# A change to a kernel

A Trainium2 kernel in raw Bass for eight cores. Each change is traced through the code before it is run; then its result is given, and at the end why.

## The inputs

From the reference program:

~~~python
kernel_name = 'mk_recurrent_d1_jaxref_r8_2e92ee'
~~~

The reference program's inputs, by name, type and shape, before any split over the cores:

~~~text
L0_attn_x: float32 [1, 1024, 512]
L0_attn_wq_a: float32 [192, 512]
L0_attn_q_norm_w: float32 [192]
L0_attn_wq_b: float32 [6144, 192]
L0_attn_wkv_a: float32 [128, 512]
L0_attn_kv_norm_w: float32 [64]
L0_attn_wkv_b: float32 [8192, 64]
L0_attn_wo: float32 [512, 4096]
L0_ffn_W_q: int32 [512, 512]
L0_ffn_scales: float32 [512, 32, 1]
L0_ffn_zeros: float32 [512, 32, 1]
L0_ffn_mask: int32 [512, 512]
L0_ffn_scale2: float32 [512, 1]
L0_ffn_bias: float32 [512]
~~~

## The kernel

This version passes the check below. Parts that the changes do not touch are left out, as marked.

~~~python
from contextlib import ExitStack
import numpy as np
import concourse.bass as bass
from concourse import mybir
ALU = mybir.AluOpType
ACT = mybir.ActivationFunctionType
AX = mybir.AxisListType
F32 = mybir.dt.float32
F32R = mybir.dt.float32r
F16 = mybir.dt.float16
I32 = mybir.dt.int32
NCORES = 8
P = 128
S, D = 1024, 512
NT, KT = S // P, D // P
NH, NOPE, ROPE, VD = 32, 128, 64, 128
QL, KL = 192, 64
QT = QL - P
HW = KL + ROPE
QROWS, KVROWS = NOPE + ROPE, NOPE + VD
NG, GS = 32, D // 32
LN_EPS, RMS_EPS = 1e-5, 1e-6
SCALE = float(np.float32(1.0) / np.sqrt(np.float32(QROWS)))
MASKED = -3.0e38
BANK = 512
RG = S // NT // NCORES
HPG = P // RG
NHG = NH // HPG
QUAD = 4
NQ = NH // QUAD
UNITS = NHG * NT
SHORTS, LONGS = [3, 0, 2, 1], [7, 4, 6, 5]
MIXED = [2, 4, 1, 7, 0, 6, 3, 5]
ATTEND = ([(hg, g) for hg in (0, 1) for g in SHORTS] + [(hg, g) for hg in (0, 1) for g in LONGS] +
          [(hg, g) for hg in (2, 3) for g in MIXED])
HEADS_OF = [hg for hg, _ in ATTEND]
GROUP = [g for _, g in ATTEND]
PAIR_HEADS = HEADS_OF[::2]
PAIRS_UNTIL = [max(k for k, of in enumerate(PAIR_HEADS) if of == hg) + 1 for hg in range(NHG)]
LONG = [g >= NT // 2 for g in GROUP]
CHUNKS_BEFORE = [sum(g // 4 + 1 for g in GROUP[:u]) for u in range(UNITS + 1)]
AHEAD = 3
def alike_before(u, back):
    alike = [v for v in range(u) if LONG[v] == LONG[u]]
    return alike[-back] if len(alike) >= back else None
PACK_MAIN, PACK_TAIL, PACK_K, PACK_PE = QUAD * P, QUAD * QT, QUAD * KL, 2 * QUAD * ROPE
PACK = PACK_MAIN + PACK_TAIL + PACK_K + PACK_PE
PAIR = 2
PACKS = 3
WO_OWN = 3
WO_RING = 10
O_RING = 4
Y_EARLY = (12, 13, 20)
LAST_Y = QUAD
EARLY_WORK = [("w", 0, 0), ("w", 1, 1), ("q", 0, 3), ("q", 1, 4), ("w", 2, 0), ("qt", 0, 1), ("qt", 1, 3), ("w", 3, 4),
              ("q", 2, 0), ("q", 3, 1)]
def schedule():
    before, after = [[] for _ in range(UNITS)], [[] for _ in range(UNITS)]
    slots = [
        (0, ("qt", 2, 0)), (0, ("qt", 3, 1)), (0, ("k", 4)), (1, ("w", 4, 0)), (1, ("k", 5)), (2, ("k", 6)), (3, ("q", 4, 1)),
        (3, ("k", 7)), (4, ("w", 5, 0)), (4, ("kt", 1)), (5, ("qt", 4, 1)), (6, ("q", 5, 0)), (7, ("w", 6, 1)), (8, ("qt", 5, 0)),
        (8, ("q", 6, 1)), (9, ("w", 7, 0)), (10, ("qt", 6, 1)), (10, ("q", 7, 0)), (11, ("qt", 7, 1)),
        (12, ("v", 0, 0)), (13, ("v", 1, 0)), (20, ("v", 2, 0)), (22, ("v", 3, 0)),
        (25, ("v", 4, 0)), (26, ("v", 5, 0)), (28, ("z", 0, 0)),
    ]
    for slot, item in slots:
        before[slot] += [item]
    y_slots = [14, 14, 16, 16, 17, 18, 18, 20, 22, 23, 23, 24, 24, 24, 24, 26, 26, 27, 28, 29, 30, 30, 31]
    for head, slot in enumerate(y_slots):
        (before if head in Y_EARLY else after)[slot] += [("y", head)]
    return before, after, y_slots
BEFORE, AFTER, Y_SLOTS = schedule()
def head_before(head):
    return head - WO_RING if head >= WO_RING else None
ROUND_HEADS, round_after = [[] for _ in range(UNITS + 1)], 0
for head in range(NH):
    before = head_before(head)
    free = 0 if before is None else Y_SLOTS[before] if before < len(Y_SLOTS) else UNITS
    round_after = max(round_after, min(UNITS, max(12 + head // 2, free + 1)))
    ROUND_HEADS[round_after].append(head)
GATE_FROM = 3
LAST_VALUES = [("v", NQ - 2, 0), ("v", NQ - 1, 2)]
BANKS = 5
BANK_USES = [[w for w in EARLY_WORK + [w for u in range(UNITS) for w in BEFORE[u] + AFTER[u] if len(w) == 3] + LAST_VALUES
              if w[2] == bank] for bank in range(BANKS)]
def f32(ap):
    return ap.bitcast(F32)
def swapped(ap):
    dims = " ".join("abc"[:len(ap.shape) - 2])
    return ap.rearrange(f"p {dims} (j e) -> p {dims} j e", e=2)[..., ::-1]
def build(nc, x, x_cols, x_own, wqa_t, wkv_a, own_tables, q_pack, wv_t, wo_t, w_int, w_mask, w_scale, w_zero,
          gate_rows, key_rope, own_mask, out):
    ctx = ExitStack()
    def sb(name, shape, dt=F32):
        return ctx.enter_context(nc.sbuf_tensor(name, shape, dt))
    def sem(name):
        return ctx.enter_context(nc.semaphore(name))
    ps_long = ctx.enter_context(nc.psum_tensor("ps_long", [P, 2 * BANK], F32))
    ps_short = ctx.enter_context(nc.psum_tensor("ps_short", [P, BANK], F32))
    ps_t = [ctx.enter_context(nc.psum_tensor(f"ps_t{i}", [P, BANK], F32)) for i in range(2)]
    ps_pv = ctx.enter_context(nc.psum_tensor("ps_pv", [P, BANK], F32))
    ps_gap = ctx.enter_context(nc.psum_tensor("ps_gap", [P, BANK], F32))
    ps_y = ctx.enter_context(nc.psum_tensor("ps_y", [P, BANK], F32))
    work_bank = [ps_gap, ps_y, ps_long[:, 0:BANK], ps_t[0], ps_t[1]]
    last_y = [w[:, 0:D // 2] for w in (ps_short, ps_long[:, BANK:2 * BANK])]
    ident = sb("ident", [P, P])
    causal = sb("causal", [P, S])
    rope_k = sb("rope_k", [P, 2, 2, NT // 2, ROPE])
    ln_eps, rms_eps = sb("ln_eps", [P, 1]), sb("rms_eps", [P, 1])
    rows_own = sb("rows_own", [P, 2 * ROPE + QL + KL])
    cos_q, sin_q = rows_own[:, 0:ROPE], rows_own[:, ROPE:2 * ROPE]
    qw_row, kvw_row = rows_own[:, 2 * ROPE:2 * ROPE + QL], rows_own[:, 2 * ROPE + QL:2 * ROPE + QL + KL]
    gate_pair = rope_k[:, :, :, :, :].rearrange("p h s t c -> p h (s t c)")
    scale2_row, bias_row = gate_pair[:, 0, :], gate_pair[:, 1, :]
    x_t = sb("x_t", [P, NT, D])
    w_gate = x_t[:, 0:KT, :]
    gate_mask = x_t[:, KT:2 * KT, :]
    w_gate_int, mask_int = w_gate.bitcast(I32), gate_mask.bitcast(I32)
    own = sb("own", [P, D])
    own_t = sb("own_t", [P, KT, P])
    gate = sb("gate", [P, D])
    k_hi, k_lo = sb("k_hi", [P, S], F32R), sb("k_lo", [P, S], F32R)
    v_parts = sb("v_parts", [P, NT, 2 * KL], F16)
    qn = sb("qn", [P, QL + QT])
    qn_hi, qn_lo = sb("qn_hi", [P, 2, P], F32R), sb("qn_lo", [P, 2, P], F32R)
    pack = [sb(f"pack{i}", [P, PACK]) for i in range(PACKS)]
    b_hi = [sb(f"b_hi{i}", [P, 2, QUAD, HW], F32R) for i in range(2)]
    b_lo = [sb(f"b_lo{i}", [P, QUAD, HW], F32R) for i in range(2)]
    q_row = [sb(f"q_row{i}", [P, QUAD, HW]) for i in range(2)]
    rot_a, rot_b = sb("rot_a", [P, QUAD, ROPE]), sb("rot_b", [P, QUAD, ROPE])
    turn_a, turn_b = sb("turn_a", [P, QUAD, ROPE]), sb("turn_b", [P, QUAD, ROPE])
    q_hi = [sb(f"q_hi{i}", [P, NT, HPG, RG], F32R) for i in range(NHG)]
    q_lo = [sb(f"q_lo{i}", [P, NT, HPG, RG], F32R) for i in range(NHG)]
    sm_long = [sb(f"sm_long{i}", [P, S]) for i in range(2)]
    sm_short = [sb(f"sm_short{i}", [P, BANK]) for i in range(2)]
    p_long = [sb(f"p_long{i}", [P, S]) for i in range(2)]
    p_short = [sb(f"p_short{i}", [P, BANK]) for i in range(2)]
    pt_hi_long = [sb(f"pt_hi_long{i}", [P, S], F16) for i in range(2)]
    pt_lo_long = [sb(f"pt_lo_long{i}", [P, S], F16) for i in range(2)]
    pt_hi_short = [sb(f"pt_hi_short{i}", [P, BANK], F16) for i in range(2)]
    pt_lo_short = [sb(f"pt_lo_short{i}", [P, BANK], F16) for i in range(2)]
    row_min, row_sum, row_rcp = sb("row_min", [P, UNITS]), sb("row_sum", [P, UNITS]), sb("row_rcp", [P, UNITS])
    o_row = [sb(f"o_row{i}", [P, 2 * KL]) for i in range(O_RING)]
    o_t = [sb(f"o_t{i}", [P, NT, HPG, RG]) for i in range(2)]
    wv = [sb(f"wv{i}", [P, HPG, VD]) for i in range(2)]
    oh_hi, oh_lo = sb("oh_hi", [P, HPG, P], F32R), sb("oh_lo", [P, HPG, P], F32R)
    wo_raw = [sb(f"wo_raw{i}", [P, QUAD, D]) for i in range(2)]
    wo_hi = [sb(f"wo_hi{i}", [P, D], F32R) for i in range(WO_OWN)]
    wo_lo = [sb(f"wo_lo{i}", [P, D], F32R) for i in range(WO_OWN)]
    wo_places = [(wo_hi[i][:, :], wo_lo[i][:, :]) for i in range(WO_OWN)]
    for w in b_hi:
        halves = w[:, :, :, :].rearrange("p s h c -> p s (h c)")
        wo_places += [(halves[:, 0, :], halves[:, 1, :])]
    wo_places += [tuple(w[:, :, :].rearrange("p h c -> p (h c)") for w in b_lo)]
    for hg in range(2):
        for w in (q_hi[hg], q_lo[hg]):
            flat = w[:, :, :, :].rearrange("p t h r -> p (t h r)")
            wo_places += [(flat[:, 0:D], flat[:, D:2 * D])]
    def wo_parts(head):
        return wo_places[head % WO_RING]
    gate_scale, gate_zero = wo_raw
    wqa = sm_long[0][:, 0:KT * QL].rearrange("p (k c) -> p k c", k=KT)
    k_rows = sm_long[1][:, :].rearrange("p (t c) -> p t c", t=NT)
    wkva = sm_short[0]
    wkva_c = gate[:, :].rearrange("p (k c) -> p k c", k=KT)
    x_rows = [w[:, i * HPG // 2:(i + 1) * HPG // 2, :].rearrange("p h c -> p (h c)") for w in wv for i in range(2)]
    x_rows += [wo_raw[0][:, i, :] for i in range(NT // 2)]
    own_n = p_short[0]
    result = p_short[0]
    squares, key_raw = [w[:, D:D + 4 * ROPE].rearrange("p (t c) -> p t c", t=4) for w in p_long]
    kv = [ps_long[:, j * BANK:(j + 1) * BANK].rearrange("p (t c) -> p t c", t=4) for j in range(2)]
    key_bank = [ps_short, ps_long[:, 0:BANK]]
    junk = sb("junk", [P, QL])
    wkva_stat, wkva_mv = sb("wkva_stat", [P, 6]), sb("wkva_mv", [P, 2])
    own_stat, own_mv = sb("own_stat", [P, 6]), sb("own_mv", [P, 2])
    own_rstd, own_rms = sb("own_rstd", [P, 1]), sb("own_rms", [P, 1])
    k_stat, k_mv = sb("k_stat", [P, NT, 6]), sb("k_mv", [P, NT, 2])
    k_scale, k_sq = sb("k_scale", [P, 2, NT]), sb("k_sq", [P, NT])
    act_warm = sb("act_warm", [P, 1])
    own_in, wqa_in, wkva_in, rows_in, mask_in = [sem(n) for n in ("own_in", "wqa_in", "wkva_in", "rows_in", "mask_in")]
    key_rope_in = [sem(f"key_rope_in{i}") for i in range(2)]
    x_in, x_t_in = [[sem(f"{name}{i}") for i in range(NT)] for name in ("x_in", "x_t_in")]
    pack_in = [sem(f"pack_in{i}") for i in range(PACKS)]
    wv_in = [sem(f"wv_in{i}") for i in range(2)]
    wo_in = [sem(f"wo_in{i}") for i in range(2)]
    gate_in, gate_rows_in = sem("gate_in"), sem("gate_rows_in")
    ident_ready, eps_ready, causal_ready = sem("ident_ready"), sem("eps_ready"), sem("causal_ready")
    own_step, own_std, own_n_ready, own_t_ready, own_t_taken = [sem(n) for n in (
        "own_step", "own_std", "own_n_ready", "own_t_ready", "own_t_taken")]
    qa_ready, qa_std, qa_step, qn_ready, qn_t_ready, qn_hi_ready, qn_done = [sem(n) for n in (
        "qa_ready", "qa_std", "qa_step", "qn_ready", "qn_t_ready", "qn_hi_ready", "qn_done")]
    wkva_step, wkva_t_ready, wkva_ready = sem("wkva_step"), sem("wkva_t_ready"), sem("wkva_ready")
    k_stats, k_mv_ready, squares_ready, k_sq_ready, k_sum_ready, k_scale_std, k_scale_ready = [sem(n) for n in (
        "k_stats", "k_mv_ready", "squares_ready", "k_sq_ready", "k_sum_ready", "k_scale_std", "k_scale_ready")]
    kv_ready = sem("kv_ready")
    key_raw_ready, key_rot, key_turned, key_lat_ready, k_rows_ready, k_t_ready, k_hi_ready, k_done = [sem(n) for n in (
        "key_raw_ready", "key_rot", "key_turned", "key_lat_ready", "k_rows_ready", "k_t_ready", "k_hi_ready", "k_done")]
    v_hi_ready, v_ready = sem("v_hi_ready"), sem("v_ready")
    qw_ready, qw_hi, qw_done, pe_hi, pe_lo = [sem(n) for n in ("qw_ready", "qw_hi", "qw_done", "pe_hi", "pe_lo")]
    qp_ready, qp_taken, q_rot, q_rows, qt_ready, qt_hi, qt_done = [sem(n) for n in (
        "qp_ready", "qp_taken", "q_rot", "q_rows", "qt_ready", "qt_hi", "qt_done")]
    scores_ready, masked_ready, probs_ready, rcp_ready = [sem(n) for n in ("scores_ready", "masked_ready", "probs_ready", "rcp_ready")]
    pt_ready, pt_hi, pt_done, pv_ready, o_taken = [sem(n) for n in ("pt_ready", "pt_hi", "pt_done", "pv_ready", "o_taken")]
    ot_ready, ot_taken, vp_ready, oh_hi_ready, oh_done = [sem(n) for n in ("ot_ready", "ot_taken", "vp_ready", "oh_hi_ready", "oh_done")]
    turn_ready, second_rows = sem("turn_ready"), sem("second_rows")
    wo_hi_ready, wo_done, y_ready = sem("wo_hi_ready"), sem("wo_done"), sem("y_ready")
    mask_ready, zero_taken, scaled, deq_done = sem("mask_ready"), sem("zero_taken"), sem("scaled"), sem("deq_done")
    z_ready, z_taken, z_biased, gate_ready = sem("z_ready"), sem("z_taken"), sem("z_biased"), sem("gate_ready")
    gated, own_added, result_ready, out_done = sem("gated"), sem("own_added"), sem("result_ready"), sem("out_done")
    def unit_buffers(u):
        b = sum(LONG[v] == LONG[u] for v in range(u)) % 2
        if LONG[u]:
            return ps_long, sm_long[b], p_long[b], pt_hi_long[b], pt_lo_long[b]
        return ps_short, sm_short[b], p_short[b], pt_hi_short[b], pt_lo_short[b]
    def by_group(k):
        return sorted((2 * k, 2 * k + 1), key=lambda u: GROUP[u])
    def by_row(i, tiles):
        return k_scale[:, i, tiles].unsqueeze(2).to_broadcast([P, 4, KL])
    def half_columns(half):
        return slice(half * D // 2, (half + 1) * D // 2)
    def score_start(g):
        return P if g == 4 else 0
    def wait_taken(eng, item):
        kind, j, _ = item
        if kind == "w":
            eng.wait_ge(qw_done, j + 1)
        elif kind == "q":
            eng.wait_ge(qp_taken, j + 1)
        elif kind == "qt":
            eng.wait_ge(qt_done, j + 1)
        elif kind == "v":
            eng.wait_ge(oh_done, j + 1)
        else:
            eng.wait_ge(z_taken, 1)
    def wait_bank_free(eng, item):
        uses = BANK_USES[item[2]]
        at = uses.index(item)
        if at > 0:
            wait_taken(eng, uses[at - 1])
        elif item[2] == 1:
            eng.wait_ge(wkva_ready, 1)
        elif item[2] == 2:
            eng.wait_ge(masked_ready, UNITS)
    def by_quad(table):
        return table.unsqueeze(1).to_broadcast([P, QUAD, ROPE])
    def pairs(w):
        return w.rearrange("p h (j e) -> p h j e", e=2)
    def wait_pack(eng, j):
        eng.wait_ge(pack_in[j % PACKS], 16 * (j // PACKS + 1))
    def wait_rope_lows(eng, j):
        eng.wait_ge(pe_lo, 2 * (j + 1))
    def wait_rows(eng, j):
        if j % 2:
            eng.wait_ge(second_rows, j // 2 + 1)
        else:
            eng.wait_ge(q_rows, j // 2 + 1)
    def pack_parts(j):
        w, tail, keys, rope = pack[j % PACKS], PACK_MAIN, PACK_MAIN + PACK_TAIL, PACK - PACK_PE
        return w[:, 0:tail], w[:, tail:keys], w[:, keys:rope], w[:, rope:PACK].rearrange("p (s h c) -> p s h c", s=2, h=QUAD)
    def tail_rows(w, odd):
        halves = [w[rows, 1, :, :].rearrange("p (q o) c -> p q o c", o=PAIR)[:, :, odd, :] for rows in (slice(0, QT), slice(QT, P))]
        return halves[::-1] if odd else halves
    def rope_tails(j):
        return pack_parts(j)[3][QT:P, 1], b_hi[j % 2][QT:P, 1, :, KL:HW]
    def tail_products(bank, odd):
        at = work_bank[bank][odd * QT:(odd + 1) * QT, QUAD * KL:2 * QUAD * KL]
        return at.rearrange("p (q o c) -> p q o c", q=QUAD // PAIR, o=PAIR)[:, :, odd, :]
    block = ctx.enter_context(nc.Block())
    @block.sync
    def _(sp):
        def load_pack(j):
            if j >= PACKS:
                sp.wait_ge(qw_ready, j - PACKS + 1)
                wait_rope_lows(sp, j - PACKS)
            sp.dma_start(pack[j % PACKS][:, :], q_pack[j]).then_inc(pack_in[j % PACKS], 16)
        def load_wv(hg):
            if hg < 2:
                sp.wait_ge(k_stats, NT // 2)
            else:
                sp.wait_ge(vp_ready, 2 * (hg - 1))
            sp.dma_start(wv[hg % 2][:, :, :], wv_t[hg]).then_inc(wv_in[hg % 2], 16)
        def load_wo(q):
            if q < 2:
                sp.wait_ge(deq_done, KT)
            else:
                sp.wait_ge(wo_done, QUAD * (q - 1))
            sp.dma_start(wo_raw[q % 2][:, :, :], wo_t[q]).then_inc(wo_in[q % 2], 16)
        def load_own():
            sp.dma_start(own[:, :], x_own).then_inc(own_in, 16)
        def load_key_weights():
            sp.dma_start(wkva[:, :], wkv_a).then_inc(wkva_in, 16)
        def load_query_weights():
            sp.dma_start(wqa, wqa_t).then_inc(wqa_in, 16)
        def load_own_tables():
            sp.dma_start(rows_own[:, :], own_tables).then_inc(rows_in, 16)
        def load_own_mask():
            sp.dma_start(causal[:, S - P:S], own_mask).then_inc(mask_in, 16)
        def load_key_rope(half):
            sp.dma_start(rope_k[:, half, :, :, :], key_rope[half]).then_inc(key_rope_in[half], 16)
        def load_x(i):
            sp.dma_start(x_rows[i], x[i * P:(i + 1) * P, :]).then_inc(x_in[i], 16)
        def load_x_t(i):
            sp.dma_start(x_t[:, i, :], x_cols[i]).then_inc(x_t_in[i], 16)
        load_own()
        load_key_weights()
        load_pack(0)
        load_x_t(0)
        load_query_weights()
        load_x_t(1)
        load_own_tables()
        load_pack(1)
        load_x_t(2)
        load_x_t(3)
        for i in range(4):
            load_x(i)
        load_key_rope(0)
        load_own_mask()
        load_pack(2)
        load_pack(3)
        for i in range(4, NT):
            load_x_t(i)
            load_x(i)
        load_key_rope(1)
        load_pack(4)
        load_pack(5)
        load_wv(0)
        load_pack(6)
        load_pack(7)
        sp.wait_ge(k_stats, NT)
        sp.dma_start(gate_scale[:, :, :], w_scale).then_inc(gate_in, 16)
        sp.dma_start(gate_zero[:, :, :], w_zero).then_inc(gate_in, 16)
        sp.wait_ge(kv_ready, NT)
        sp.dma_start(w_gate_int, w_int).then_inc(gate_in, 16)
        sp.dma_start(mask_int, w_mask).then_inc(gate_in, 16)
        sp.wait_ge(k_rows_ready, 4)
        sp.dma_start(gate_pair, gate_rows).then_inc(gate_rows_in, 16)
        load_wv(1)
        load_wo(0)
        load_wo(1)
        load_wo(2)
        load_wo(3)
        load_wv(2)
        load_wo(4)
        load_wo(5)
        load_wv(3)
        load_wo(6)
        load_wo(7)
        for half in range(2):
            cols = half_columns(half)
            sp.wait_ge(result_ready, half + 1)
            sp.dma_start(out[:, cols], result[:, cols]).then_inc(out_done, 16)
        sp.wait_ge(out_done, 32)
    @block.tensor
    def _(pe):
        def split_product(dst, a_hi, a_lo, w_hi, w_lo, first=True, last=True):
            pe.matmul(dst, a_hi, w_hi, start=first, stop=False)
            pe.matmul(dst, a_hi, w_lo, start=False, stop=False)
            return pe.matmul(dst, a_lo, w_hi, start=False, stop=last)
        def query_weights(j, bank):
            dst = work_bank[bank]
            main, tail, wk, _ = pack_parts(j)
            wait_pack(pe, j)
            for h in range(QUAD):
                keys = slice(h * KL, (h + 1) * KL)
                pe.matmul(dst[:, keys], main[:, h * P:(h + 1) * P], wk[:, keys], start=True, stop=True)
            for pair in range(QUAD // PAIR):
                both = slice(pair * PAIR * KL, (pair + 1) * PAIR * KL)
                mm = pe.matmul(dst[:, QUAD * KL + pair * P:QUAD * KL + (pair + 1) * P], tail[:, both], wk[:, both],
                               start=True, stop=True)
            mm.then_inc(qw_ready, 1)
        def queries(j, bank):
            pe.wait_ge(qw_done, j + 1)
            wait_rope_lows(pe, j)
            if j == 0:
                pe.wait_ge(qn_done, 1)
            dst = work_bank[bank][:, :]
            flat = lambda w: w.rearrange("p h c -> p (h c)")
            hi, lo, tail = flat(b_hi[j % 2][:, 0, :, :]), flat(b_lo[j % 2][:, :, :]), flat(b_hi[j % 2][:, 1, :, :])
            pe.matmul(dst, qn_hi[:, 0, :], hi, start=True, stop=False)
            pe.matmul(dst, qn_hi[:, 0, :], lo, start=False, stop=False)
            pe.matmul(dst, qn_lo[:, 0, :], hi, start=False, stop=False)
            pe.matmul(dst, qn_hi[:, 1, :], tail, start=False, stop=False)
            pe.matmul(dst, qn_lo[:, 1, :], tail, start=False, stop=True).then_inc(qp_ready, 1)
        def query_transposes(j, bank):
            wait_rows(pe, j)
            for h in range(QUAD):
                mm = pe.transpose(work_bank[bank][:, h * P:(h + 1) * P], q_row[j % 2][:, h, :], ident[:, :])
            mm.then_inc(qt_ready, 1)
        def value_products(j, bank):
            hg, half = j // 2, j % 2
            pe.wait_ge(ot_taken, PAIRS_UNTIL[hg])
            pe.wait_ge(wv_in[hg % 2], 16 * (hg // 2 + 1))
            for i in range(QUAD):
                h = half * QUAD + i
                mm = pe.matmul(work_bank[bank][:, i * P:(i + 1) * P], wv[hg % 2][:, h, :], o_t[hg % 2][:, :, h, :],
                               start=True, stop=True)
            mm.then_inc(vp_ready, 1)
        def gate_product(bank):
            pe.wait_ge(deq_done, KT)
            for k in range(KT):
                mm = pe.matmul(work_bank[bank][:, :], own_t[:, k, :], w_gate[:, k, :], start=k == 0, stop=k == KT - 1)
            mm.then_inc(z_ready, 1)
        def attended_transposes(k):
            pe.wait_ge(o_taken, 2 * k + 2)
            for i, u in enumerate(by_group(k)):
                mm = pe.transpose(ps_pv[:, i * P:(i + 1) * P], o_row[u % O_RING][:, :], ident[:, :])
            mm.then_inc(ot_ready, 1)
        def output_product(head, dst=None, cols=slice(0, D)):
            if head % QUAD == 0:
                pe.wait_ge(oh_done, head // QUAD + 1)
            if head % PAIR == 0:
                pe.wait_ge(wo_done, head + PAIR)
            if head == 0:
                wait_taken(pe, [w for w in BANK_USES[1]][-1])
            h, (w_hi, w_lo) = head % HPG, wo_parts(head)
            split_product(ps_y[:, :] if dst is None else dst, oh_hi[:, h, :], oh_lo[:, h, :], w_hi[:, cols], w_lo[:, cols],
                          first=head in (0, NH - LAST_Y), last=head in (NH - LAST_Y - 1, NH - 1)).then_inc(y_ready, 1)
        def work(item):
            if len(item) == 3:
                wait_bank_free(pe, item)
            if item[0] == "k":
                key_product(item[1])
            elif item[0] == "kt":
                key_transposes(item[1])
            elif item[0] == "w":
                query_weights(item[1], item[2])
            elif item[0] == "q":
                queries(item[1], item[2])
            elif item[0] == "qt":
                query_transposes(item[1], item[2])
            elif item[0] == "v":
                value_products(item[1], item[2])
            elif item[0] == "z":
                gate_product(item[2])
            else:
                output_product(item[1])
        def scores(u):
            hg, g = ATTEND[u]
            if u == HEADS_OF.index(hg):
                pe.wait_ge(qt_done, 2 * hg + 2)
            if u == 0:
                pe.wait_ge(k_done, 1)
            if u == LONG.index(True):
                pe.wait_ge(k_done, 2)
            if (v := alike_before(u, 1)) is not None:
                pe.wait_ge(masked_ready, v + 1)
            dst, width, start = unit_buffers(u)[0], (g + 1) * P, score_start(g)
            rows = lambda w: w[hg][:, g, :, :].rearrange("p h r -> p (h r)")
            for c in range(0, start + width, BANK):
                at, end = max(c, start), max(min(c + BANK, start + width), c + 2 * P)
                keys = slice(at - start, end - start)
                mm = split_product(dst[:, at:end], rows(q_hi), rows(q_lo), k_hi[:, keys], k_lo[:, keys])
            mm.then_inc(scores_ready, 1)
        def prob_transposes(u):
            g, probs = GROUP[u], unit_buffers(u)[2]
            pe.wait_ge(probs_ready, u + 1)
            for c in range(g // 4 + 1):
                k = CHUNKS_BEFORE[u] + c
                if k >= 2:
                    pe.wait_ge(pt_done, k - 1)
                else:
                    wait_taken(pe, BANK_USES[3 + k][-1])
                for b in range(4 * c, min(4 * c + 4, g + 1)):
                    mm = pe.transpose(ps_t[k % 2][:, (b % 4) * P:(b % 4 + 1) * P], probs[:, b * P:(b + 1) * P], ident[:, :])
                mm.then_inc(pt_ready, 1)
        def weighted_latents(u):
            g = GROUP[u]
            hi, lo = unit_buffers(u)[3:5]
            if u % 2:
                pe.wait_ge(o_taken, u)
            elif u >= 2:
                pe.wait_ge(ot_taken, u // 2)
            for b in range(g + 1):
                if b % 4 == 0:
                    pe.wait_ge(pt_done, CHUNKS_BEFORE[u] + b // 4 + 1)
                blk = slice(b * P, (b + 1) * P)
                pe.matmul(ps_pv[:, 0:2 * KL], hi[:, blk], v_parts[:, b, :], start=b == 0, stop=False)
                mm = pe.matmul(ps_pv[:, 0:KL], lo[:, blk], v_parts[:, b, 0:KL], start=False, stop=b == g)
            mm.then_inc(pv_ready, 1)
        def key_product(i):
            pe.wait_ge(x_t_in[i], 16)
            if i == 0:
                pe.wait_ge(wkva_ready, 1)
            for k in range(KT):
                mm = pe.matmul(kv[i // 4][:, i % 4, :], x_t[:, i, k * P:(k + 1) * P], wkva_c[:, k, :], start=k == 0, stop=k == KT - 1)
            mm.then_inc(kv_ready, 1)
        def key_transposes(half):
            pe.wait_ge(k_rows_ready, 2 * half + 2)
            for t in range(4):
                mm = pe.transpose(key_bank[half][:, t * P:(t + 1) * P], k_rows[:, 4 * half + t, :], ident[:, :])
            mm.then_inc(k_t_ready, 1)
        def query_latent_transposes():
            pe.wait_ge(qn_ready, 1)
            for part in range(2):
                mm = pe.transpose(ps_short[:, part * P:(part + 1) * P], qn[:, part * P:(part + 1) * P], ident[:, :])
            mm.then_inc(qn_t_ready, 1)
        def warm_up(products):
            pe.wait_ge(ident_ready, 2)
            for _ in range(products):
                pe.transpose(ps_t[0][:, 0:P], ident[:, :], ident[:, :])
        def own_transposes():
            pe.wait_ge(own_n_ready, 1)
            for k in range(KT):
                mm = pe.transpose(ps_short[:, k * P:(k + 1) * P], own_n[:, k * P:(k + 1) * P], ident[:, :])
            mm.then_inc(own_t_ready, 1)
        def key_weight_transposes():
            pe.wait_ge(wkva_step, 3)
            for k in range(KT):
                mm = pe.transpose(ps_y[:, k * P:(k + 1) * P], wkva[:, k * P:(k + 1) * P], ident[:, :])
            mm.then_inc(wkva_t_ready, 1)
        def own_products():
            pe.wait_ge(own_t_taken, 1)
            pe.wait_ge(wqa_in, 16)
            for k in range(KT):
                mm = pe.matmul(ps_pv[:, 0:QL], own_t[:, k, :], wqa[:, k, :], start=k == 0, stop=k == KT - 1)
            mm.then_inc(qa_ready, 1)
        warm_up(16)
        own_transposes()
        key_weight_transposes()
        work(EARLY_WORK[0])
        key_product(0)
        own_products()
        key_product(1)
        work(EARLY_WORK[1])
        key_product(2)
        query_latent_transposes()
        key_product(3)
        for item in EARLY_WORK[2:6]:
            work(item)
        key_transposes(0)
        work(EARLY_WORK[6])
        scores(0)
        work(EARLY_WORK[7])
        scores(1)
        work(EARLY_WORK[8])
        prob_transposes(0)
        scores(2)
# ... lines 538 to 568 left out
    def _(act):
# ... lines 570 to 591 left out
        def round_rope_weights(j):
            wait_pack(act, j)
            if j >= 2:
                act.wait_ge(qp_ready, j - 1)
            act.copy(b_hi[j % 2][:, :, :, KL:HW], pack_parts(j)[3]).then_inc(pe_hi, 1)
        def query_weights_taken(j, bank):
            hi = b_hi[j % 2]
            act.wait_ge(qw_ready, j + 1)
            act.copy(hi[:, 0, :, 0:KL], work_bank[bank][:, 0:QUAD * KL].rearrange("p (h c) -> p h c", h=QUAD))
            for odd in range(PAIR):
                op = act.copy(tail_rows(hi, odd)[0][:, :, 0:KL], tail_products(bank, odd))
            op.then_inc(qw_hi, 1)
        def attended_columns(k):
            act.wait_ge(ot_ready, k + 1)
            hg, (low, high) = PAIR_HEADS[k], [GROUP[u] for u in by_group(k)]
            if hg >= 2:
                act.wait_ge(vp_ready, 2 * (hg - 1))
            act.copy(o_t[hg % 2][:, low:high + 1:high - low, :, :].rearrange("p t h r -> p t (h r)"),
                     ps_pv[:, 0:2 * P].rearrange("p (t c) -> p t c", t=2)).then_inc(ot_taken, 1)
        def softmax_exp(u):
            _, masked, probs, _, _ = unit_buffers(u)
            width = (GROUP[u] + 1) * P
            act.wait_ge(masked_ready, u + 1)
            if (v := alike_before(u, 2)) is not None:
                act.wait_ge(pt_ready, CHUNKS_BEFORE[v + 1])
            act.activation(probs[:, 0:width], masked[:, 0:width], ACT.Exp, scale=-1.0, bias=row_min[:, u:u + 1],
                           accum_out=row_sum[:, u:u + 1]).then_inc(probs_ready, 1)
        def prob_parts(u):
            g, hi = GROUP[u], unit_buffers(u)[3]
            if (v := alike_before(u, 2)) is not None:
                act.wait_ge(pv_ready, v + 1)
            for c in range(g // 4 + 1):
                k = CHUNKS_BEFORE[u] + c
                width = min(BANK, (g + 1) * P - c * BANK)
                act.wait_ge(pt_ready, k + 1)
                act.copy(hi[:, c * BANK:c * BANK + width], ps_t[k % 2][:, 0:width]).then_inc(pt_hi, 1)
        def attended_rows(u):
            act.wait_ge(pv_ready, u + 1)
            act.wait_ge(rcp_ready, u + 1)
            if u >= O_RING:
                act.wait_ge(ot_ready, (u - O_RING) // 2 + 1)
            act.activation(o_row[u % O_RING][:, :], ps_pv[:, 0:2 * KL], ACT.Copy,
                           scale=row_rcp[:, u:u + 1]).then_inc(o_taken, 1)
        def mask_numbers(k):
            if k == 0:
                act.wait_ge(gate_in, 64)
            act.copy(gate_mask[:, k, :], mask_int[:, k, :]).then_inc(mask_ready, 1)
        act.wait_ge(eps_ready, 2)
        act.activation(act_warm[:, :], ln_eps[:, :], ACT.Sqrt)
        def own_deviations():
            act.wait_ge(own_step, 2)
            act.activation(own_rstd[:, :], own_mv[:, 1:2], ACT.Sqrt, bias=ln_eps[:, :]).then_inc(own_std, 1)
        def own_taken():
            act.wait_ge(own_t_ready, 1)
            act.copy(own_t[:, :, :], ps_short[:, :].rearrange("p (k t) -> p k t", k=KT)).then_inc(own_t_taken, 1)
        def key_weights_taken():
            act.wait_ge(wkva_t_ready, 1)
            act.copy(wkva_c, ps_y[:, :].rearrange("p (k c) -> p k c", k=KT)).then_inc(wkva_ready, 1)
        def query_norm_squares():
            act.wait_ge(qa_ready, 1)
            act.activation(junk[:, :], ps_pv[:, 0:QL], ACT.Square, accum_out=own_rms[:, :]).then_inc(qa_std, 1)
            act.wait_ge(qa_std, 1)
            act.activation(own_rms[:, :], own_rms[:, :], ACT.Sqrt, scale=1.0 / QL, bias=rms_eps[:, :]).then_inc(qa_std, 1)
        def query_latents_taken():
            act.wait_ge(qn_t_ready, 1)
            act.copy(qn_hi[:, :, :], ps_short[:, 0:2 * P].rearrange("p (s t) -> p s t", s=2)).then_inc(qn_hi_ready, 1)
        def key_squares(half):
            act.wait_ge(kv_ready, 4 * half + 4)
            if half:
                act.wait_ge(k_sq_ready, 1)
            act.activation(squares, kv[half][:, :, 0:KL], ACT.Square, scale=KL ** -0.5).then_inc(squares_ready, 1)
        def key_rope_columns(half):
            act.wait_ge(kv_ready, 4 * half + 4)
            if half:
                act.wait_ge(key_turned, 1)
            act.copy(key_raw, kv[half][:, :, KL:HW]).then_inc(key_raw_ready, 1)
        def key_scales(half):
            tiles = slice(4 * half, 4 * half + 4)
            act.wait_ge(k_sum_ready, 2 * half + 2)
            act.activation(k_scale[:, :, tiles], k_scale[:, :, tiles], ACT.Sqrt).then_inc(k_scale_std, 1)
        def keys_taken(half):
            act.wait_ge(k_t_ready, half + 1)
            act.copy(k_hi[:, half * BANK:(half + 1) * BANK], key_bank[half][:, :]).then_inc(k_hi_ready, 1)
# ... lines 675 to 699 left out
        for u in range(UNITS):
# ... lines 701 to 713 left out
            if u == 4:
                keys_taken(1)
            if GATE_FROM <= u < GATE_FROM + KT:
                mask_numbers(u - GATE_FROM)
        attended_columns(UNITS // 2 - 1)
        for item in LAST_VALUES:
# ... lines 720 to 723 left out
    def _(dve):
# ... lines 725 to 761 left out
        def row_reciprocal(u):
            dve.wait_ge(probs_ready, u + 1)
            dve.reciprocal(row_rcp[:, u:u + 1], row_sum[:, u:u + 1]).then_inc(rcp_ready, 1)
        def prob_rests(u):
            g = GROUP[u]
            hi, lo = unit_buffers(u)[3:5]
            for c in range(g // 4 + 1):
                k = CHUNKS_BEFORE[u] + c
                width = min(BANK, (g + 1) * P - c * BANK)
                cols = slice(c * BANK, c * BANK + width)
                dve.wait_ge(pt_hi, k + 1)
                dve.tensor_tensor(lo[:, cols], ps_t[k % 2][:, 0:width], hi[:, cols], ALU.subtract).then_inc(pt_done, 1)
        def query_weight_rests(j, bank):
            hi, lo = b_hi[j % 2], b_lo[j % 2]
            dve.wait_ge(qw_hi, j + 1)
            dve.tensor_tensor(lo[:, :, 0:KL], work_bank[bank][:, 0:QUAD * KL].rearrange("p (h c) -> p h c", h=QUAD),
                              f32(hi[:, 0, :, 0:KL]), ALU.subtract)
            for odd in range(PAIR):
                high, low = [w[:, :, 0:KL] for w in tail_rows(hi, odd)]
                op = dve.tensor_tensor(low, tail_products(bank, odd), f32(high), ALU.subtract)
            op.then_inc(qw_done, 1)
        def round_output_weights(head):
            q = head // QUAD
            dve.wait_ge(wo_in[q % 2], 16 * (q // 2 + 1))
            if (before := head_before(head)) is not None:
                dve.wait_ge(y_ready, before + 1)
            elif head >= WO_OWN + 3:
                dve.wait_ge(scores_ready, 2 * PAIRS_UNTIL[(head - WO_OWN - 3) // 2])
            elif head >= WO_OWN:
                dve.wait_ge(qp_ready, NQ)
            dve.tensor_copy(wo_parts(head)[0], wo_raw[q % 2][:, head % QUAD, :]).then_inc(wo_hi_ready, 1)
        def zero_off(k):
            dve.wait_ge(gate_in, 64)
            dve.tensor_tensor(w_gate[:, k, :], w_gate_int[:, k, :], gate_zero[:, k, :], ALU.subtract).then_inc(zero_taken, 1)
        def own_statistics():
            dve.wait_ge(own_in, 16)
            dve.bn_stats(own_stat[:, :], own[:, :]).then_inc(own_step, 1)
            dve.wait_ge(own_step, 1)
            dve.bn_aggr(own_mv[:, :], own_stat[:, :]).then_inc(own_step, 1)
        def own_rows_normalised():
            dve.wait_ge(own_std, 1)
            dve.reciprocal(own_rstd[:, :], own_rstd[:, :]).then_inc(own_step, 1)
            dve.wait_ge(own_step, 3)
            dve.tensor_scalar(own_n[:, :], own[:, :], own_mv[:, 0:1], own_rstd[:, :], ALU.subtract, ALU.mult).then_inc(own_n_ready, 1)
        def key_weight_statistics():
            dve.wait_ge(wkva_in, 16)
            dve.bn_stats(wkva_stat[:, :], wkva[:, :]).then_inc(wkva_step, 1)
            dve.wait_ge(wkva_step, 1)
            dve.bn_aggr(wkva_mv[:, :], wkva_stat[:, :]).then_inc(wkva_step, 1)
        def key_weights_centred():
            dve.wait_ge(wkva_step, 2)
            dve.tensor_scalar(wkva[:, :], wkva[:, :], wkva_mv[:, 0:1], None, ALU.subtract).then_inc(wkva_step, 1)
        def query_rows(j):
            rope = q_row[j % 2][:, :, KL:HW]
            dve.wait_ge(qp_taken, j + 1)
            dve.wait_ge(rows_in, 16)
            dve.tensor_tensor(turn_a[:, :, :], rope, by_quad(cos_q), ALU.mult).then_inc(turn_ready, 1)
            dve.tensor_tensor(pairs(turn_b[:, :, :]), swapped(rope), pairs(by_quad(sin_q)), ALU.mult).then_inc(turn_ready, 1)
            dve.wait_ge(turn_ready, 2 * (j // 2 + 1))
            dve.tensor_tensor(rope, turn_a[:, :, :], turn_b[:, :, :], ALU.add).then_inc(second_rows, 1)
        def key_statistics(i):
            dve.wait_ge(x_in[i], 16)
            dve.bn_stats(k_stat[:, i, :], x_rows[i]).then_inc(k_stats, 1)
        def key_variances(half):
            for i in range(4 * half, 4 * half + 4):
                dve.wait_ge(k_stats, i + 1)
                dve.bn_aggr(k_mv[:, i, :], k_stat[:, i, :]).then_inc(k_mv_ready, 1)
        def key_sums(half):
            tiles = slice(4 * half, 4 * half + 4)
            dve.wait_ge(squares_ready, half + 1)
            dve.tensor_reduce(k_sq[:, tiles], squares, AX.X, ALU.add).then_inc(k_sq_ready, 1)
        def key_norms(half):
            tiles = slice(4 * half, 4 * half + 4)
            dve.wait_ge(k_mv_ready, 4 * half + 4)
            dve.tensor_scalar(k_scale[:, 0, tiles], k_mv[:, tiles, 1], LN_EPS, None, ALU.add).then_inc(k_sum_ready, 1)
            dve.wait_ge(k_sum_ready, 2 * half + 1)
            dve.wait_ge(k_sq_ready, half + 1)
            dve.scalar_tensor_tensor(out=k_scale[:, 1, tiles], in0=k_scale[:, 0, tiles], scalar=RMS_EPS, in1=k_sq[:, tiles],
                                     op0=ALU.mult, op1=ALU.add).then_inc(k_sum_ready, 1)
        def query_latents():
            dve.wait_ge(qa_std, 2)
            dve.reciprocal(own_rms[:, :], own_rms[:, :]).then_inc(qa_step, 1)
            dve.wait_ge(qa_step, 1)
            dve.wait_ge(rows_in, 16)
            dve.scalar_tensor_tensor(out=qn[:, 0:QL], in0=ps_pv[:, 0:QL], scalar=own_rms[:, :], in1=qw_row,
                                     op0=ALU.mult, op1=ALU.mult).then_inc(qa_step, 1)
            dve.wait_ge(qa_step, 2)
            dve.tensor_copy(qn[:, QL:QL + QT], qn[:, P:QL]).then_inc(qn_ready, 1)
        def query_latent_rests():
            dve.wait_ge(qn_hi_ready, 1)
            dve.tensor_tensor(qn_lo[:, :, :], ps_short[:, 0:2 * P].rearrange("p (s t) -> p s t", s=2), f32(qn_hi[:, :, :]),
                              ALU.subtract).then_inc(qn_done, 1)
        def key_reciprocals(half):
            tiles = slice(4 * half, 4 * half + 4)
            dve.wait_ge(k_scale_std, half + 1)
            dve.reciprocal(k_scale[:, :, tiles], k_scale[:, :, tiles]).then_inc(k_scale_ready, 1)
        def key_latents(half):
            tiles = slice(4 * half, 4 * half + 4)
            dve.wait_ge(k_scale_ready, half + 1)
            dve.tensor_tensor(k_rows[:, tiles, 0:KL], kv[half][:, :, 0:KL], by_row(1, tiles), ALU.mult).then_inc(key_lat_ready, 1)
        def key_rope_scaled(half):
            tiles = slice(4 * half, 4 * half + 4)
            rope = k_rows[:, tiles, KL:HW]
            dve.wait_ge(k_scale_ready, half + 1)
            dve.wait_ge(key_turned, half + 1)
            dve.tensor_tensor(rope, rope, by_row(0, tiles), ALU.mult).then_inc(k_rows_ready, 1)
        def key_weights(half):
            latents = k_rows[:, 4 * half:4 * half + 4, 0:KL]
            dve.wait_ge(key_lat_ready, half + 1)
            dve.wait_ge(rows_in, 16)
            dve.tensor_tensor(latents, latents, kvw_row.unsqueeze(1).to_broadcast([P, 4, KL]), ALU.mult).then_inc(k_rows_ready, 1)
        def key_rests(half):
            cols = slice(half * BANK, (half + 1) * BANK)
            dve.wait_ge(k_hi_ready, half + 1)
            dve.tensor_tensor(k_lo[:, cols], key_bank[half][:, :], f32(k_hi[:, cols]), ALU.subtract).then_inc(k_done, 1)
# ... lines 877 to 905 left out
        for u in range(UNITS):
# ... lines 907 to 918 left out
            if u == 4:
# ... lines 920 to 923 left out
                key_rests(1)
            if GATE_FROM <= u < GATE_FROM + KT:
                zero_off(u - GATE_FROM)
            for item in BEFORE[u] + AFTER[u]:
                work(item)
# ... lines 929 to 947 left out
    def _(pool):
# ... lines 949 to 955 left out
        def rope_weights(j):
            hi, lo = b_hi[j % 2], b_lo[j % 2]
            pool.wait_ge(pe_hi, j + 1)
            pool.tensor_tensor(lo[:, :, KL:HW], pack_parts(j)[3][:, 0], f32(hi[:, 0, :, KL:HW]), ALU.subtract).then_inc(pe_lo, 1)
            raw, low = rope_tails(j)
            pool.wait_ge(pe_lo, 2 * j + 1)
            pool.tensor_tensor(low, raw, f32(low), ALU.subtract).then_inc(pe_lo, 1)
            pool.wait_ge(pe_lo, 2 * j + 2)
        def query_rows(j):
            rope = q_row[j % 2][:, :, KL:HW]
            pool.wait_ge(qp_taken, j + 1)
            if j == 0:
                pool.wait_ge(rows_in, 16)
            pool.tensor_tensor(rot_a[:, :, :], rope, by_quad(cos_q), ALU.mult).then_inc(q_rot, 1)
            pool.tensor_tensor(pairs(rot_b[:, :, :]), swapped(rope), pairs(by_quad(sin_q)), ALU.mult).then_inc(q_rot, 1)
            pool.wait_ge(q_rot, 2 * (j // 2 + 1))
            pool.tensor_tensor(rope, rot_a[:, :, :], rot_b[:, :, :], ALU.add).then_inc(q_rows, 1)
            pool.wait_ge(q_rows, j // 2 + 1)
        def output_weights(head):
            q, (w_hi, w_lo) = head // QUAD, wo_parts(head)
            w = wo_raw[q % 2][:, head % QUAD, :]
            pool.wait_ge(wo_hi_ready, head + 1)
            pool.tensor_tensor(w_lo, w, f32(w_hi), ALU.subtract).then_inc(wo_done, 1)
        def dequantise(k):
            if k == 0:
                pool.wait_ge(gate_in, 64)
            pool.wait_ge(zero_taken, k + 1)
            pool.tensor_tensor(w_gate[:, k, :], w_gate[:, k, :], gate_scale[:, k, :], ALU.mult).then_inc(scaled, 1)
            pool.wait_ge(scaled, k + 1)
            pool.wait_ge(mask_ready, k + 1)
            pool.tensor_tensor(w_gate[:, k, :], w_gate[:, k, :], gate_mask[:, k, :], ALU.mult).then_inc(deq_done, 1)
        def key_rows_turned(half):
            tiles = slice(4 * half, 4 * half + 4)
            pool.wait_ge(key_raw_ready, half + 1)
            pool.wait_ge(key_rope_in[half], 16)
            cos, sin = rope_k[:, half, 0, :, :], rope_k[:, half, 1, :, :]
            pool.tensor_tensor(rot_a[:, :, :], key_raw, cos, ALU.mult).then_inc(key_rot, 1)
            pool.tensor_tensor(pairs(rot_b[:, :, :]), swapped(key_raw), pairs(sin), ALU.mult).then_inc(key_rot, 1)
            pool.wait_ge(key_rot, 2 * half + 2)
            pool.tensor_tensor(k_rows[:, tiles, KL:HW], rot_a[:, :, :], rot_b[:, :, :], ALU.add).then_inc(key_turned, 1)
            pool.wait_ge(key_turned, half + 1)
        def value_parts(half):
            tiles = slice(4 * half, 4 * half + 4)
            pool.wait_ge(k_rows_ready, 2 * half + 2)
            pool.tensor_copy(v_parts[:, tiles, 0:KL], k_rows[:, tiles, 0:KL]).then_inc(v_hi_ready, 1)
            pool.wait_ge(v_hi_ready, half + 1)
            pool.tensor_tensor(v_parts[:, tiles, KL:2 * KL], k_rows[:, tiles, 0:KL], v_parts[:, tiles, 0:KL],
                               ALU.subtract).then_inc(v_ready, 1)
# ... lines 1004 to 1011 left out
        for u in range(UNITS):
# ... lines 1013 to 1021 left out
            for head in ROUND_HEADS[u]:
                output_weights(head)
            if GATE_FROM <= u < GATE_FROM + KT:
                dequantise(u - GATE_FROM)
            if ("z", 0, 0) in BEFORE[u]:
                pool.wait_ge(z_taken, 1)
# ... lines 1028 to 1031 left out
def rope_tables():
    freqs = np.float32(1.0) / np.power(np.float32(10000.0), np.arange(0, ROPE, 2, dtype=np.float32) / np.float32(ROPE))
    angles = np.outer(np.arange(S, dtype=np.float32), freqs.astype(np.float32))
    cos = np.repeat(np.cos(angles), 2, axis=1).astype(np.float32)
    sin = np.repeat(np.sin(angles), 2, axis=1).astype(np.float32)
    sin[:, 0::2] *= np.float32(-1.0)
    return cos, sin
def own_rows(w, core):
    return np.ascontiguousarray(w.reshape(P, NCORES, -1)[:, core])
def by_partition(w):
    return np.ascontiguousarray(w.reshape(-1, P, w.shape[-1]).transpose(1, 0, 2))
def kernel(**inputs):
# ... lines 1044 to 1086 left out
    args = {name: nc.dram_tensor(name, w.shape, mybir.dt.from_np(w.dtype), kind="ExternalInput").ap()
            for name, w in in_maps[0].items()}
    out = nc.dram_tensor("out", (P, D), F32, kind="ExternalOutput").ap()
# ... lines 1090 to 1093 left out
~~~

## The check

Each version is built for the chip and then run in the instruction-level simulator with its race detector on. The run must end, and the outputs must be finite and agree with the reference within bounds. A version can fail by a data race, a semaphore race, a deadlock, NaN or inf, wrong values, a read of memory that it has not written, or a refusal by the build. The simulator fills memory that was never written with NaN and refuses most reads of bytes that still belong to an earlier tile.

## Change 1, to the kernel above

~~~diff
--- before.py
+++ after.py
@@ -78,7 +78,7 @@
     free = 0 if before is None else Y_SLOTS[before] if before < len(Y_SLOTS) else UNITS
     round_after = max(round_after, min(UNITS, max(12 + head // 2, free + 1)))
     ROUND_HEADS[round_after].append(head)
-GATE_FROM = 3
+GATE_FROM = 7
 LAST_VALUES = [("v", NQ - 2, 0), ("v", NQ - 1, 2)]
 BANKS = 5
 BANK_USES = [[w for w in EARLY_WORK + [w for u in range(UNITS) for w in BEFORE[u] + AFTER[u] if len(w) == 3] + LAST_VALUES
@@ -322,18 +322,18 @@
             load_x(i)
         load_key_rope(1)
         load_pack(4)
-        load_pack(5)
         load_wv(0)
-        load_pack(6)
-        load_pack(7)
         sp.wait_ge(k_stats, NT)
         sp.dma_start(gate_scale[:, :, :], w_scale).then_inc(gate_in, 16)
+        load_pack(5)
         sp.dma_start(gate_zero[:, :, :], w_zero).then_inc(gate_in, 16)
         sp.wait_ge(kv_ready, NT)
         sp.dma_start(w_gate_int, w_int).then_inc(gate_in, 16)
+        load_pack(6)
         sp.dma_start(mask_int, w_mask).then_inc(gate_in, 16)
         sp.wait_ge(k_rows_ready, 4)
         sp.dma_start(gate_pair, gate_rows).then_inc(gate_rows_in, 16)
+        load_pack(7)
         load_wv(1)
         load_wo(0)
         load_wo(1)
~~~

### Trace

1. Diff by hunk.
   - `GATE_FROM = 3` becomes 7: ACT `mask_numbers(k)`, DVE `zero_off(k)` and Pool `dequantise(k)` move from u = 3..6 to u = 7..10. They touch w_gate and gate_mask (in x_t), gate_scale and gate_zero (wo_raw), and mask_ready, zero_taken, scaled, deq_done.
   - SP queue: pack 5 moves behind k_stats ≥ 8 and the gate_scale DMA. Pack 6 moves behind kv_ready ≥ 8 and the w_int DMA. Pack 7 moves behind k_rows_ready ≥ 4 and the gate_rows DMA. `load_wv(0)` now precedes packs 5 to 7.

2. Do all three gate loops still agree? First trip u = 7 gives k = 0, a middle trip u = 9 gives k = 2, the last u = 10 gives k = 3. Each of the three printed guards uses the same constant. Pool waits `zero_taken, k + 1`, `scaled, k + 1` and `mask_ready, k + 1`; the engines that raise them reach k in the same order. Within a unit, mask_numbers and zero_off wait only for gate_in 64, so no ring among them arises.

3. Are the gate inputs whole when read? The four DMAs on gate_in add 16 each, so 64 needs all four in full. ACT waits 64 at k = 0, DVE at every k, Pool at k = 0. By the Trainium skill's DMA page only the full count means that all the data landed. A later read cannot weaken that.

4. Can wo_raw be overwritten too soon now that dequantisation ends later? `load_wo(0)` and `load_wo(1)` wait `deq_done, KT`, which is the fourth final product at u = 10. gate_scale was last read by the `scaled` product and gate_zero by zero_off, both ahead of that through waits. The wait moves with the work.

5. Can head rounding meet dequantisation the wrong way round? For head 0, round_after = max(0, min(32, max(12, 1))) = 12. Pool runs dequantise(3) at u = 10 and output_weights(0) at 12. Its partner waits wo_in, and load_wo needs deq_done 4, already reached by then. With GATE_FROM + KT = 11 < 12 there is no inversion on Pool. The DVE loop places zero_off(3) at 10; its placement of the rounding is left out, though a ready wo_hi is first needed at 12. The z product is in slot 28 and waits deq_done 4.

6. x_t reuse: w_int and mask_int still wait kv_ready 8, so every key product has read x_t. scale and zero still wait k_stats 8, so x_rows 4..7 in wo_raw[0] have been read. gate_rows still waits k_rows_ready 4, behind key_turned for both halves. No wait was removed.

7. Pack slot reuse: packs 5, 6, 7 refill slots 2, 0, 1 after qw_ready 3, 4, 5 and pe_lo 6, 8, 10, inside load_pack itself. Those waits travel with the call. pack_in targets stay 32, 48, 48, in order per slot: pack 3 to 6 and 4 to 7 remain in issue order with a consumption wait between.

8. Deadlock, pack 7: does anything leading to k_rows_ready 4 need it? PE uses it in ("w", 7) at slot 9; kt 1 is at slot 4. ACT `round_rope_weights(7)` waits qp_ready 6, which is q5 at slot 6, behind kt 1, which itself waits k_rows_ready 4. So ACT could not pass this point before those rows in the old version either.

9. Pack 6: its first ACT use waits qp_ready 5, which is q4 in slot 3. The next PE item is k7, which waits only x_t_in[7], issued long before. kv_ready reaches 8 with no further ACT help. PE uses pack 6 at slot 7.

10. Pack 5: PE needs it at slot 4, ACT rounding needs qp_ready 4, which is the last early item. SP now needs k_stats 8 first. key_statistics(i) waits only x_in[i], issued earlier. Its place on the DVE queue is left out, and so is that of round_rope_weights(5) on ACT. A ring would arise if ACT rounded pack 5 ahead of a softmax that DVE awaits before its eighth statistics. The printed lines do not show that; this remains open.

11. Do the loads of wv and wo later in the queue suffer? `load_wv(1)` waits k_stats 4. Value product v2 is at slot 20, and pack 7's condition, qw_ready 5 with pe_lo 10, comes from w4 at slot 1 and its lows. load_wo(0) now holds SP until u = 10, yet only wv 2, 3 and wo loads follow it, all needed from 12 on.

12. Weighing: no data wait was dropped and no new buffer overlap appears. The riskiest new dependency is pack 5 behind `sp.wait_ge(k_stats, NT)`; key_statistics depends solely on x loads already issued, which closes it except for hidden queue order. The forecast is a pass, with deadlock as the remaining risk.

Verdict before the run: it passes the check (chance of passing: 80 in 100).

### Result

The version passed the check.

## Why change 1 passed

A near version deadlocked:

~~~text
DeadlockException: Deadlock detected!
simulate(): machine quiescent with 22 timeline(s) still parked — deadlock:
  core 0 I-106: parked on SemWait { wait: SyncWait { sync_type: semaphore, id: 202, ant_name: Some("deq_done"), wait_mode: sem_ge_imm, wait_value: Some(4), wait_reg: None }, receive_overhead_ns: 0 }
  core 0 I-1711: parked on SemWait { wait: SyncWait { sync_type: semaphore, id: 181, ant_name: Some("masked_ready"), wait_mode: sem_ge_imm, wait_value: Some(17), wait_reg: None }, receive_overhead_ns: 4 }
[cut]
~~~

From that version to this one:

~~~diff
--- before.py
+++ after.py
@@ -79,5 +79,5 @@
     round_after = max(round_after, min(UNITS, max(12 + head // 2, free + 1)))
     ROUND_HEADS[round_after].append(head)
-GATE_FROM = 9
+GATE_FROM = 7
 LAST_VALUES = [("v", NQ - 2, 0), ("v", NQ - 1, 2)]
 BANKS = 5
~~~

The easiest place to break was the order of Pool work against the SP queue. `load_wo(0)` waits `deq_done, KT`, that is 4. In each unit Pool runs `for head in ROUND_HEADS[u]: output_weights(head)` before `dequantise(u - GATE_FROM)`. `ROUND_HEADS[12]` holds heads 0 and 1. `output_weights(0)` waits for `wo_hi_ready` 1, whose DVE producer waits for the first 16 on `wo_in[0]`, which only `load_wo(0)` raises.

With `GATE_FROM = 7`, `dequantise(3)` stands at u = 10, two units ahead, so the fourth `deq_done` does not need those heads. With 9 it stands at u = 12, behind `output_weights(0)`. Pool waits for DVE, DVE for the load, and SP for Pool.

The message shows I-106 parked on `deq_done` 4, the wait in `load_wo`. I-1711 waits for `masked_ready` 17, likely ACT or PE work starved because DVE stands at the `wo_in` wait. The Pool and DVE waits are in the cut part or not named, so that link is read from the code.

The rule comes from the code: each queue meets its waits in program order, and the fourth product must precede the first head that needs it. The moved packs carry their `qw_ready` and `pe_lo` waits inside `load_pack`.

On a chip. No chip run of this version is shown, and a pass in the simulator leaves that open.

The trace in hindsight. The forecast was right. Step 5 decided it: it put `dequantise(3)` at u = 10 and head 0 at 12 and followed head, load and `deq_done`, the ring that the near version closes. It did not note that heads run before `dequantise` inside a unit, so a `dequantise(3)` in unit 12 itself (`GATE_FROM = 9`) would already fail. Step 11 is false in "only wv 2, 3 and wo loads follow": the two output DMAs from `result` also follow `load_wo(0)` on SP. They wait for `result_ready`, so the conclusion stands. Step 12 named pack 5 as the riskiest dependency; the near run shows that the gate position had the nearer edge. Step 10 rested on left-out DVE and ACT order, and the pass settles its open doubt for the simulator's run.

To carry over. When work that frees a buffer is moved to a later unit, find the first item on the same queue that needs the load into that buffer, and check the order inside the unit too: here the last `dequantise` must come before `output_weights(0)` at unit 12.
